# A change to a kernel

A Trainium2 kernel in raw Bass. Each change is traced through the code before it is run; then its result is given, and at the end why.

## The reference

~~~python
import numpy as np
import jax
import jax.numpy as jnp
def _softmax(x, axis=-1):
    return jax.nn.softmax(x, axis=axis)
def _gelu(x):
    return jax.nn.gelu(x, approximate=True)
def _silu(x):
    return jax.nn.silu(x)
def _sigmoid(x):
    return jax.nn.sigmoid(x)
def _layernorm(x, axis=-1, eps=1e-05):
    m = jnp.mean(x, axis=axis, keepdims=True)
    v = jnp.var(x, axis=axis, keepdims=True)
    return (x - m) / jnp.sqrt(v + eps)
def _scatter_add(tgt, idx, src, axis=0):
    return tgt.at[idx].add(src)
def _segment_sum(src, seg, n):
    return jax.ops.segment_sum(src, seg, n)
kernel_name = 'mk_adj_preln_d2_adj_r2_860890'
def setup_inputs(seed: int=0):
    np.random.seed(seed)
    _w = jnp.asarray
    def _rec_inputs():
        import jax
        import jax.numpy as jnp
        _gk = jax.random.key(seed)
        x = -0.0002928 + 1 * jax.random.normal(jax.random.fold_in(_gk, 1), (2048, 256), jnp.float32)
        _a = jax.random.bernoulli(jax.random.fold_in(_gk, 2), 0.0078125, (2048, 2048))
        _a = jnp.logical_or(_a, jnp.swapaxes(_a, -1, -2))
        _a = jnp.logical_or(_a, jnp.eye(2048, dtype=bool))
        _af = _a.astype(jnp.float32)
        _af = _af * jax.random.uniform(jax.random.fold_in(_gk, 3), (2048, 2048), jnp.float32, 0.05, 1)
        adj = _af
        return (x, adj)
    x, adj = _rec_inputs()
    def _L0_gnn_setup():
        import jax, jax.numpy as jnp
        import numpy as np
        N, IN_DIM, OUT_DIM = (4096, 256, 256)
        ALPHA = 0.2
        EPS = 1e-09
        key = jax.random.key(seed)
        k1, k2, k3, k4, k5 = jax.random.split(key, 5)
        feat = jax.random.normal(k1, (N, IN_DIM), dtype=jnp.float32)
        counting_attn = jax.random.uniform(k2, (N, N), dtype=jnp.float32)
        W = jax.random.normal(k3, (IN_DIM, OUT_DIM), dtype=jnp.float32) / np.sqrt(IN_DIM)
        attn_l = jax.random.normal(k4, (OUT_DIM, 1), dtype=jnp.float32) * 0.1
        attn_r = jax.random.normal(k5, (OUT_DIM, 1), dtype=jnp.float32) * 0.1
        return {'feat': feat, 'counting_attn': counting_attn, 'W': W, 'attn_l': attn_l, 'attn_r': attn_r}
    _L0_gnn_all = _L0_gnn_setup()
    _L0_gnn_in = {k: v for k, v in _L0_gnn_all.items() if k in ('W', 'attn_l', 'attn_r')}
    del _L0_gnn_all
    def _L1_gnn_setup():
        import jax, jax.numpy as jnp
        import numpy as np
        N, D_IN, D_ATTN, STEPS, P_NUC, TAU = (2048, 256, 64, 2, 0.9, 1.0)
        LN_EPS = 1e-05
        def _xavier(key, shape):
            fan_in, fan_out = (shape[-2], shape[-1])
            lim = np.sqrt(6.0 / (fan_in + fan_out))
            return jax.random.uniform(key, shape, jnp.float32, -lim, lim)
        def _adj_from_feats(Xa, W1, W2, W3):
            Q = Xa @ W1
            K = Xa @ W3
            logits = Q @ W2 @ K.T / TAU
            idx = jnp.argsort(-logits, axis=1)
            vals = jnp.take_along_axis(logits, idx, axis=1)
            csum = jnp.cumsum(jax.nn.softmax(vals, axis=1), axis=1)
            k_i = jnp.sum(csum < P_NUC, axis=1) + 1
            ranks = jnp.arange(logits.shape[1])[None, :]
            keep_sorted = ranks < k_i[:, None]
            inv = jnp.argsort(idx, axis=1)
            keep = jnp.take_along_axis(keep_sorted, inv, axis=1)
            masked = jnp.where(keep, logits, -jnp.inf)
            return jax.nn.softmax(masked, axis=1)
        key = jax.random.key(seed)
        ks = jax.random.split(key, 9)
        return {'X': jax.random.normal(ks[0], (N, D_IN), jnp.float32), 'S': jax.random.uniform(ks[1], (N, N), jnp.float32), 'W1': _xavier(ks[2], (D_IN, D_ATTN)), 'W2': _xavier(ks[3], (D_ATTN, D_ATTN)), 'W3': _xavier(ks[4], (D_IN, D_ATTN)), 'U1': _xavier(ks[5], (STEPS, D_IN, D_IN)), 'U2': _xavier(ks[6], (STEPS, D_IN, D_IN)), 'U3': _xavier(ks[7], (STEPS, D_IN, D_IN)), 'gamma': jnp.ones((D_IN,), jnp.float32), 'beta': jnp.zeros((D_IN,), jnp.float32)}
    _L1_gnn_all = _L1_gnn_setup()
    _L1_gnn_in = {k: v for k, v in _L1_gnn_all.items() if k in ('W1', 'W2', 'W3', 'U1', 'U2', 'U3', 'gamma', 'beta')}
    del _L1_gnn_all
    return {'x': x, 'adj': adj, 'L0_gnn_W': _L0_gnn_in['W'], 'L0_gnn_attn_l': _L0_gnn_in['attn_l'], 'L0_gnn_attn_r': _L0_gnn_in['attn_r'], 'L1_gnn_W1': _L1_gnn_in['W1'], 'L1_gnn_W2': _L1_gnn_in['W2'], 'L1_gnn_W3': _L1_gnn_in['W3'], 'L1_gnn_U1': _L1_gnn_in['U1'], 'L1_gnn_U2': _L1_gnn_in['U2'], 'L1_gnn_U3': _L1_gnn_in['U3'], 'L1_gnn_gamma': _L1_gnn_in['gamma'], 'L1_gnn_beta': _L1_gnn_in['beta']}
def reference(x, adj, L0_gnn_W, L0_gnn_attn_l, L0_gnn_attn_r, L1_gnn_W1, L1_gnn_W2, L1_gnn_W3, L1_gnn_U1, L1_gnn_U2, L1_gnn_U3, L1_gnn_gamma, L1_gnn_beta):
    import jax
    import jax.numpy as jnp
    def _L0_gnn_ref(feat, counting_attn, W, attn_l, attn_r):
        import jax, jax.numpy as jnp
        import numpy as np
        N, IN_DIM, OUT_DIM = (4096, 256, 256)
        ALPHA = 0.2
        EPS = 1e-09
        h = feat @ W
        a1 = h @ attn_l
        a2 = h @ attn_r
        a = jax.nn.leaky_relu(a1 + a2.T, ALPHA)
        a = a - jnp.max(a, axis=1, keepdims=True)
        nomi = jnp.exp(a) * counting_attn
        deno = jnp.sum(nomi, axis=1, keepdims=True)
        a_nor = nomi / (deno + EPS)
        ret = jax.nn.elu(a_nor @ h)
        return ret
    def _L1_gnn_ref(X, S, W1, W2, W3, U1, U2, U3, gamma, beta):
        import jax, jax.numpy as jnp
        import numpy as np
        N, D_IN, D_ATTN, STEPS, P_NUC, TAU = (2048, 256, 64, 2, 0.9, 1.0)
        LN_EPS = 1e-05
        def _xavier(key, shape):
            fan_in, fan_out = (shape[-2], shape[-1])
            lim = np.sqrt(6.0 / (fan_in + fan_out))
            return jax.random.uniform(key, shape, jnp.float32, -lim, lim)
        def _adj_from_feats(Xa, W1, W2, W3):
            Q = Xa @ W1
            K = Xa @ W3
            logits = Q @ W2 @ K.T / TAU
            idx = jnp.argsort(-logits, axis=1)
            vals = jnp.take_along_axis(logits, idx, axis=1)
            csum = jnp.cumsum(jax.nn.softmax(vals, axis=1), axis=1)
            k_i = jnp.sum(csum < P_NUC, axis=1) + 1
            ranks = jnp.arange(logits.shape[1])[None, :]
            keep_sorted = ranks < k_i[:, None]
            inv = jnp.argsort(idx, axis=1)
            keep = jnp.take_along_axis(keep_sorted, inv, axis=1)
            masked = jnp.where(keep, logits, -jnp.inf)
            return jax.nn.softmax(masked, axis=1)
        n = X.shape[0]
        S = S + jnp.eye(n, dtype=X.dtype)
        Rf = S / jnp.clip(S.sum(axis=1, keepdims=True), 1e-12)
        Rb = S / jnp.clip(S.sum(axis=0), 1e-12)[:, None]
        Xf, Xb, Xa = (X, X, X)
        Z = jnp.zeros_like(X)
        for s in range(STEPS):
            A = _adj_from_feats(Xa, W1, W2, W3)
            Xf = Rf @ Xf
            Xb = Rb @ Xb
            Xa = A @ Xa
            Z = Z + (Xf @ U1[s] + Xb @ U2[s] + Xa @ U3[s])
        Y = X + Z
        mu = Y.mean(axis=-1, keepdims=True)
        var = Y.var(axis=-1, keepdims=True)
        return (Y - mu) / jnp.sqrt(var + LN_EPS) * gamma + beta
    h = jnp.maximum(_layernorm(x, axis=-1), 0.0)
    x = x + _L0_gnn_ref(h, adj, L0_gnn_W, L0_gnn_attn_l, L0_gnn_attn_r)
    h = jnp.maximum(_layernorm(x, axis=-1), 0.0)
    x = x + _L1_gnn_ref(h, adj, L1_gnn_W1, L1_gnn_W2, L1_gnn_W3, L1_gnn_U1, L1_gnn_U2, L1_gnn_U3, L1_gnn_gamma, L1_gnn_beta)
    return x
_drawn_inputs = setup_inputs
def setup_inputs(seed=0):
    import zlib
    import numpy as np
    out = dict(_drawn_inputs(seed))
    spreads = {'L1_gnn_gamma': (1.0, 0.2), 'L1_gnn_beta': (0.0, 0.1)}
    factors = {}
    for name, (base, spread) in spreads.items():
        noise = np.random.default_rng([zlib.crc32(name.encode()), seed]).standard_normal(out[name].shape)
        drawn = base * np.exp(spread * noise) if base else spread * noise
        out[name] = jnp.asarray(drawn.astype(out[name].dtype))
    for name, factor in factors.items():
        out[name] = (out[name] * factor).astype(out[name].dtype)
    return out
~~~

## The kernel

This version passes the check below. Parts that the changes do not touch are left out, as marked.

~~~python
import concourse.bass as bass
import concourse.mybir as mybir
from concourse.alu_op_type import AluOpType as ALU
N = 2048
D = 256
DA = 64
P = 128
NT = N // P
KD = D // P
BANK = 512
NQ = N // BANK
ALPHA = 0.2
EPS_ATT = 1e-9
EPS_LN = 1e-5
P_NUC = 0.9
LOG2_RANGE = 15.0
STEPS = 20
RATIO = [2.0 ** (LOG2_RANGE / 2 ** (k + 1)) for k in range(STEPS)]
LOW_END = (1 - P_NUC) / N * (1 - 1e-5)
COARSE = (5, 8)
FINE = (9, 12)
LIFTS = (2, 4)
MARGIN = 1 + 1e-6
SLOTS = 4
SEG = 64
NSEG = N // SEG
NC = 8 * NSEG
SIDE_FIRST = (4, 3)
FIRST_BETWEEN = ((1, 1, 3, 0), (0, 0, 0, 3))
EARLY = (4, 1)
LIFTS_BEFORE = ({"mix": 1, "spread": 1, "use_mix": 1, "use_spread": 1}, {"mix": 1, "second": 4})
PLACES = ((3, 3, 16), (0, 0, 8))
CHECK_EARLY = 2
H2_FIRST = 6
OUT_PARTS = ((0, NT // 2 - 1), (NT // 2 - 1, NT - 2), (NT - 2, NT))
def staggered(items):
    tasks = []
    for i in range(len(items) + 2):
        for lag, what in enumerate(("", "turn_", "use_")):
            if 0 <= i - lag < len(items):
                kind, t = items[i - lag]
                tasks.append((what + kind, t))
    return tasks
def order_of_step(step):
    side = [("spread" if step == 0 else "second", t) for t in range(NT)]
    first, side = side[:SIDE_FIRST[step]], side[SIDE_FIRST[step]:]
    first = staggered(first) if step == 0 else first
    tasks = []
    if step == 0:
        tasks += [("xt", q) for q in range(6)] + [("gk", 0), ("gk", 1), ("xt", 6), ("xt", 7), ("gk", 2), ("gk", 3)]
    for t, n in zip(range(SLOTS), FIRST_BETWEEN[step]):
        tasks += [("logits", t)] + first[:n]
        first = first[n:]
    tasks += first
    for a in range(0, NT, 2):
        logits = [("logits", t + SLOTS) for t in (a, a + 1) if t + SLOTS < NT]
        mixes = [("mix", a), ("mix", a + 1)]
        now, side = side[:2], side[2:]
        for logit in logits[:1]:
            tasks.insert(len(tasks) - EARLY[step], logit)
        tasks += [("flip", a), ("flip", a + 1)] + logits[1:]
        if step == 0:
            if a == NT - 2:
                tasks += mixes + [("turn_" + k, t) for k, t in mixes] + [("next_gk", NQ - 1)]
                tasks += [("use_" + k, t) for k, t in mixes]
            else:
                tasks += staggered(mixes + now)
            if a == NT - 4:
                tasks += [("next_gk", q) for q in range(NQ - 1)]
        else:
            tasks += mixes[:1] + now[:1] + mixes[1:] + now[1:]
    assert not side
    return tasks
ORDER = [order_of_step(0), order_of_step(1)]
def scalar_order(step):
    tasks, lifts = [], []
    order = list(ORDER[step])
    for t in range(0, NT - SLOTS, 2):
        order.remove(("logits", t + SLOTS))
        order.insert(order.index(("flip", t)) + 1, ("logits", t + SLOTS))
    for kind, t in order:
        if kind in LIFTS_BEFORE[step]:
            for _ in range(LIFTS_BEFORE[step][kind]):
                if lifts:
                    tasks.append(lifts.pop(0))
                    if lifts and lifts[0][0] == "steer":
                        tasks.append(lifts.pop(0))
        if kind == "flip" and t % 2 == 0:
            tasks += lifts
            lifts = []
        tasks.append((kind, t))
        if kind == "logits" and t % 2 and t > 1:
            q = t // 2
            tasks.append(("lift_from", q))
# ... lines 95 to 97 left out
def coarse_units(q, coarse, first):
    units = [("begin", q)]
    for k in range(first, coarse):
        units += [("probe", 2 * q, k), ("probe", 2 * q + 1, k)]
        units += [("compare", q, k), ("factor", q, k), ("move", q, k)]
    return units
def search_units(step):
    coarse, lifts = COARSE[step], LIFTS[step]
    pairs = NT // 2
    units = [("max", 0), ("max", 1)]
    ahead = coarse_units(0, coarse, 0)
    units += ahead[:6] + [("max", 2)] + ahead[6:11] + [("max", 3)] + ahead[11:]
    for q in range(pairs):
        units += [("collect", 2 * q), ("collect", 2 * q + 1), ("resolve", q)]
# ... lines 112 to 116 left out
        before, check, after = PLACES[step]
# ... lines 118 to 121 left out
    def __init__(self, sem):
        self.sem, self.n = sem, 0
    def on(self, ins, by=1):
        self.n += by
        ins.then_inc(self.sem, by)
        return self.n
def build(nc, x, adj, W, attn_l, attn_r, W1, W2, W3, U1, U2, U3, gamma, beta, out):
    from contextlib import ExitStack
    f32 = mybir.dt.float32
    ACT = mybir.ActivationFunctionType
    AX = mybir.AxisListType.X
    adjT_dram = nc.dram_tensor("adjT_scratch", [NT, P, NT * P], f32, kind="Internal").ap()
    x1_dram = nc.dram_tensor("x1_scratch", [P, NT * D], f32, kind="Internal").ap()
    rows = lambda ap: ap.rearrange("(t p) d -> p t d", p=P)
    with ExitStack() as ctx:
        def sb(name, shape):
            return ctx.enter_context(nc.sbuf_tensor(name, shape, f32))
        def sem(name):
            return ctx.enter_context(nc.semaphore(name))
# ... lines 141 to 143 left out
        XT = sb("XT", [P, KD, N])
# ... lines 145 to 186 left out
        lost_any = ctx.enter_context(nc.sbuf_tensor("lost_any", [P, NT], mybir.dt.int32))
        arena = sb("arena", [P, 33792])
        at = [0]
        def view(words):
            v = arena[:, at[0]:at[0] + words]
            at[0] += words
            return v
# ... lines 194 to 210 left out
        lifted = ctx.enter_context(nc.sbuf_tensor("lifted", [P, 4 * D], f32))
# ... lines 212 to 215 left out
        at[0] = 0
        V = view(NT * 2 * D).rearrange("p (t d) -> p t d", t=NT)
        V3 = view(NT * D).rearrange("p (t d) -> p t d", t=NT)
        GT = view(N)
        KT = view(N // 2)
        E = view(SLOTS * N).rearrange("p (s n) -> p s n", s=SLOTS)
        AT = view(2 * N).rearrange("p (s n) -> p s n", s=2)
        ST = view(2 * N).rearrange("p (s n) -> p s n", s=2)
        nat = view(2 * D).rearrange("p (s n) -> p s n", s=2)
        natT = view(2 * D).rearrange("p (s n) -> p s n", s=2)
        yA = view(2 * 2 * D).rearrange("p (s n) -> p s n", s=2)
        x1r = arena[:, 0:NT * D]
        top8, sum2, sum4 = (st6[:].rearrange("p a b -> p (a b)")[:, 32 * i:32 * i + 32].rearrange("p (s n) -> p s n", s=2)
                            for i in range(3))
        cut = yt
        gam = arena[:, NT * D:NT * D + D]
        bet = arena[:, NT * D + D:NT * D + 2 * D]
        nth, aim, above, signs, rest, nlift0, nlift1, side_of = off1, off2, deno, rden, sm, sm2, rsum, csum
        junk = mbuf[:].bitcast(mybir.dt.uint8).rearrange("p (s n) -> p s n", s=2)
        junk2 = ctx.enter_context(nc.sbuf_tensor("junk2", [P, 2, NC], mybir.dt.uint8))
        Lp = ctx.enter_context(nc.psum_tensor("Lp", [P, NQ, BANK], f32))
        pr = ctx.enter_context(nc.psum_tensor("pr", [P, 2, BANK], f32))
        tr = ctx.enter_context(nc.psum_tensor("tr", [P, 2, BANK], f32))
# ... lines 239 to 251 left out
        exp_set = sem("exp_set")
        att_set = sem("att_set")
        rsum_set = sem("rsum_set")
        colacc_set = sem("colacc_set")
        adjq_full, adjq_free = sem("adjq_full"), sem("adjq_free")
        attq_full, attq_free = sem("attq_full"), sem("attq_free")
        tr_full, tr_free = sem("tr_full"), sem("tr_free")
        pr_full, pr_free = sem("pr_full"), sem("pr_free")
        l_full, l_free = sem("l_full"), sem("l_free")
        max_set = sem("max_set")
        keep_set = sem("keep_set")
        lift_set = sem("lift_set")
        lost_set, any_set = sem("lost_set"), sem("any_set")
        slow_done = sem("slow_done")
        rz_set = sem("rz_set")
        ym_set, ee_set, x1_set = sem("ym_set"), sem("ee_set"), sem("x1_set")
        y_set = sem("y_set")
        eye_set = sem("eye_set")
        inv_set = sem("inv_set")
        xb_set = sem("xb_set")
        out_set = sem("out_set")
        vec_done, act_done, pool_done = sem("vec_done"), sem("act_done"), sem("pool_done")
        TR_H = 0
        TR_W1 = TR_H + NT // 2
        TR_X = TR_W1 + 1
        PR_WL = 0
        PR_A2 = PR_WL + 1
        PR_W12 = PR_A2 + NQ
        PR_H2 = PR_W12 + 1
        PR_Y = PR_H2 + NT
        PR_CS = PR_Y + NT
        PR_GK = PR_CS + 1
        Y_KINDS = (("use_mix", "use_spread"), ("mix", "second"))
        uses = {"xt": (1, 0, 0), "gk": (0, 2, 0), "next_gk": (0, 2, 0), "logits": (0, 0, 0), "flip": (4, 0, 0), "mix": (0, 1, 0), "turn_mix": (1, 0, 0), "use_mix": (0, 1, 1),
                "spread": (0, 1, 0), "turn_spread": (1, 0, 0), "use_spread": (0, 2, 1), "second": (0, 1, 1)}
        TRU, PRU, YU = {}, {}, {}
        ntr, npr, ny = TR_X, PR_GK, 0
        for step in range(2):
            for kind, t in ORDER[step]:
                key = (step, kind, t)
                TRU[key], PRU[key], YU[key] = ntr, npr, ny
                a, b, c = uses[kind] if (step == 0 or kind != "mix") else (0, 1, 1)
                ntr, npr, ny = ntr + a, npr + b, ny + c
        GK_DONE = [PRU[(0, "gk", NQ - 1)] + 2, PRU[(0, "next_gk", NQ - 1)] + 2]
        LN_PARTS = ((0, NT), (0, NT - 4), (NT - 4, NT), (0, NT - 2), (NT - 2, NT))
        items = [(k, t) for k, t in ORDER[0] if k in ("mix", "spread")]
        y_parts = [(s, k, t) for s in range(2) for k, t in ORDER[s] if k in Y_KINDS[s]]
        panels = [(s, k, t) for s in range(2) for k, t in ORDER[s] if k in ("spread", "second")]
        CHECK_BEFORE, seen = [], 0
        for s in range(2):
            for kind, t in ORDER[s]:
                if kind == "flip" and t % 2 == 0:
                    seen = s * NT // 2 + t // 2 + 1
                    for m in range(max(0, len(CHECK_BEFORE) - CHECK_EARLY), len(CHECK_BEFORE)):
                        CHECK_BEFORE[m] = seen
                if kind in Y_KINDS[s]:
                    CHECK_BEFORE.append(seen)
        block = ctx.enter_context(nc.Block())
        @block.sync
        def _(sp):
            sp.dma_start(We[:, :, 0:D], rows(W)).then_inc(w0_in, 16)
            for i, a in enumerate((attn_l, attn_r)):
                sp.dma_start(albc[:, i, :],
                             a.rearrange("d o -> o d").to_broadcast([P, D])).then_inc(w0_in, 16)
            for i in range(4):
                part = slice(i * NT // 4, (i + 1) * NT // 4)
                sp.dma_start(Xb[:, part, :], rows(x)[:, part, :]).then_inc(x_in[i], 16)
            def load_adj(t):
                if t >= 3:
                    u = t - 2
                    sp.wait_ge(att_set, u)
                    sp.wait_ge(rsum_set, u)
                    sp.wait_ge(colacc_set, u)
                    sp.wait_ge(adjq_full, 4 * u)
                sp.dma_start(adjn[:, t % 3, :], adj[t * P:(t + 1) * P, :]).then_inc(adj_in[t % 3], 16)
            load_adj(0)
            sp.dma_start(W1s[:], rows(W1)).then_inc(w1_in, 16)
            sp.dma_start(W2s[:], W2).then_inc(w1_in, 16)
            for i in range(2):
                sp.dma_start(W3s[:, :, i, :], rows(W3)).then_inc(w1_in, 16)
            for s in range(2):
                sp.dma_start(U12s[:, :, s, 0:D], rows(U1[s])).then_inc(w1_in, 16)
                sp.dma_start(U12s[:, :, s, D:2 * D], rows(U2[s])).then_inc(w1_in, 16)
                sp.dma_start(U3s[:, :, s * D:(s + 1) * D], rows(U3[s])).then_inc(w1_in, 16)
            load_adj(1)
            load_adj(2)
            for t in range(NT):
                sp.wait_ge(eye_set, t + 1)
                sp.dma_start(adjT_dram[t], adjT[:, t % 2, :]).then_inc(adjT_out[t % 2], 16)
                if t + 3 < NT:
                    load_adj(t + 3)
            sp.wait_ge(x1_set, NT)
            sp.dma_start(x1_dram, Xb[:].rearrange("p t d -> p (t d)")).then_inc(x1_out, 16)
            for s in range(2):
                sp.wait_ge(adjT_out[s], 16 * NT // 2)
            sp.wait_ge(h_set, 2 * NT)
            sp.wait_ge(pr_free, PR_CS + 1)
            for n, panel in enumerate(panels):
                if n >= 2:
                    sp.wait_ge(pr_full, PRU[panels[n - 2]] + 1)
                sp.dma_start(ST[:, n % 2, :], adjT_dram[panel[2]]).then_inc(st_in[n % 2], 16)
            sp.wait_ge(pr_full, PRU[panels[-1]] + 1)
            sp.wait_ge(x1_out, 16)
            sp.dma_start(gam, gamma.rearrange("(o d) -> o d", o=1).to_broadcast([P, D])).then_inc(x1_in, 16)
            sp.dma_start(bet, beta.rearrange("(o d) -> o d", o=1).to_broadcast([P, D])).then_inc(x1_in, 16)
            sp.dma_start(x1r, x1_dram).then_inc(x1_in, 16)
            for first, end in OUT_PARTS:
                sp.wait_ge(out_set, end)
                sp.dma_start(rows(out)[:, first:end, :], Xb[:, first:end, :]).then_inc(y_out, 16)
            sp.wait_ge(y_out, 16 * len(OUT_PARTS))
        @block.gpsimd
        def _(pool):
            done = Tally(pool_done)
            n = done.on(nc.gpsimd.memset(ident[:], 0.0))
            nc.gpsimd.memset(ones[:], 1.0).then_inc(consts_set, 1)
            pool.wait_ge(pool_done, n)
            nc.gpsimd.affine_select(out=ident[:], in_=ident[:], compare_op=ALU.not_equal, fill=1.0, base=0,
                                    pattern=[[-1, P]], channel_multiplier=1).then_inc(consts_set, 1)
            for t in range(NT):
                pool.wait_ge(adj_in[t % 3], 16 * (t // 3 + 1))
                if t == 0:
                    nc.gpsimd.tensor_copy(colacc[:], adjn[:, 0, :]).then_inc(colacc_set, 1)
                else:
                    pool.wait_ge(colacc_set, t)
                    nc.gpsimd.tensor_tensor(out=colacc[:], in0=colacc[:], in1=adjn[:, t % 3, :],
                                            op=ALU.add).then_inc(colacc_set, 1)
                pool.wait_ge(adjq_free, 4 * (t + 1))
                own = adjT[:, t % 2, t * P:(t + 1) * P]
                nc.gpsimd.tensor_tensor(out=own, in0=own, in1=ident[:], op=ALU.add).then_inc(eye_set, 1)
            pool.wait_ge(x1_out, 16)
            pool.wait_ge(h_set, 2 * NT)
            n = done.on(nc.gpsimd.tensor_copy(Xb[:], Xn[:]))
            checks = 0
            for m, (s, kind, t) in enumerate(y_parts):
                while checks < CHECK_BEFORE[m]:
                    pool.wait_ge(lost_set, checks + 1)
                    one = slice(checks, checks + 1)
                    nc.gpsimd.partition_all_reduce(lost_any[:, one], lost_pair[:, one], P,
                                                   bass.bass_isa.ReduceOp.max).then_inc(any_set, 1)
                    checks += 1
                    if checks == NT:
                        pool.wait_ge(x1_in, 48)
                        for t in range(NT):
                            nc.gpsimd.tensor_tensor(out=x1r[:, t * D:(t + 1) * D], in0=x1r[:, t * D:(t + 1) * D],
                                                    in1=bet, op=ALU.add).then_inc(xb_set, 1)
                pool.wait_ge(pool_done, n)
                pool.wait_ge(pr_free, PRU[(s, kind, t)] + 1)
                halves = 1 if kind in ("mix", "use_mix") else 2
                for i in range(halves):
                    add = nc.gpsimd.tensor_tensor(out=Xb[:, t, :], in0=Xb[:, t, :],
                                                  in1=yA[:, m % 2, i * D:(i + 1) * D], op=ALU.add)
                    if i < halves - 1:
                        n = done.on(add)
                        pool.wait_ge(pool_done, n)
                add.then_inc(y_set, 1)
                if m + 1 < len(y_parts):
                    pool.wait_ge(y_set, m + 1)
        @block.scalar
        def _(act):
            done = Tally(act_done)
            def copy(out_, in_, scale=1.0):
                return nc.scalar.activation(out_, in_, ACT.Copy, scale=scale)
            def roots(n):
                a, b = LN_PARTS[n]
                act.wait_ge(var_set, n + 1)
                nc.scalar.activation(sd[:, a:b], ve[:, a:b], ACT.Sqrt).then_inc(sqrt_set, 1)
            def normalise(t):
                nc.scalar.activation(Xn[:, t, :], Xb[:, t, :], ACT.Relu, bias=nmr[:, t:t + 1],
                                     scale=rstd[:, t:t + 1]).then_inc(h_set, 1)
            def flipped(n, q):
                act.wait_ge(tr_full, n + 1)
                copy(XT[:, :, q * 2 * P:(q + 1) * 2 * P],
                     tr[:, n % 2, :].rearrange("p (c n) -> p c n", c=KD)).then_inc(tr_free, 1)
            def a2_row(q):
                n = PR_A2 + q
                act.wait_ge(pr_full, n + 1)
                copy(a2bc[:, q * BANK:(q + 1) * BANK], pr[:, n % 2, :]).then_inc(pr_free, 1)
            def h2_rows(t):
                n = PR_H2 + t
                act.wait_ge(pr_full, n + 1)
                copy(h2[:, t, 0:D], pr[:, n % 2, 0:D]).then_inc(pr_free, 1)
# ... lines 433 to 446 left out
            act.wait_ge(tr_full, TR_W1 + 1)
            copy(W1T, tr[0:DA, TR_W1 % 2, 0:D]).then_inc(tr_free, 1)
            act.wait_ge(pr_full, PR_W12 + 1)
            w12 = pr[:, PR_W12 % 2, 0:KD * DA].rearrange("p (c n) -> p c n", c=KD)
            copy(W12[:, :, 0, :], w12)
            copy(W12[:, :, 1, :], w12).then_inc(pr_free, 1)
            def weights(t):
                if t >= 2:
                    act.wait_ge(attq_full, 4 * (t - 1))
                if t == 0:
                    act.wait_ge(pr_free, PR_A2 + NQ)
                    act.wait_ge(nm_set, 1)
                nc.scalar.activation(att[:, t % 2, :], a2bc[:], ACT.Exp, bias=off1[:, t:t + 1])
                nc.scalar.activation(att2[:, t % 2, :], a2bc[:], ACT.Exp, bias=off2[:, t:t + 1],
                                     scale=ALPHA).then_inc(exp_set, 1)
            def adj_rows(t):
                act.wait_ge(adj_in[t % 3], 16 * (t // 3 + 1))
                if t >= 2:
                    act.wait_ge(rsum_set, t - 1)
                nc.scalar.activation(junk[:, t % 2, :], adjn[:, t % 3, :], ACT.Copy,
                                     accum_out=rsum[:, t:t + 1]).then_inc(rsum_set, 1)
            def elu_exp(t):
                act.wait_ge(ym_set, t + 1)
                nc.scalar.activation(tA[:, t % 2, :], tA[:, t % 2, :], ACT.Exp).then_inc(ee_set, 1)
# ... lines 471 to 501 left out
            for step in range(2):
                moved = 0
                for task in scalar_order(step):
                    kind, t = task[0], task[1]
                    if kind in ("lift_from", "lift", "steer"):
# ... lines 507 to 514 left out
                        if kind == "lift":
                            e = E[:, t % SLOTS, :]
                            act.wait_ge(act_done, max(moved, done.n - 1))
                            done.on(nc.scalar.activation(lifted[:, 0, :], e, ACT.Relu, bias=nth[:, t:t + 1],
                                                         accum_out=above[:, t:t + 1]))
                            act.wait_ge(act_done, max(moved, done.n - 1))
                            done.on(nc.scalar.activation(lifted[:, 1, :], e, ACT.Sign, bias=nth[:, t:t + 1],
                                                         accum_out=signs[:, t:t + 1]))
# ... lines 523 to 560 left out
                    if kind in ("gk", "next_gk"):
# ... lines 562 to 570 left out
                        part = slice(half * DA, (half + 1) * DA)
                        copy(KT[part, col * BANK:(col + 1) * BANK], pr[part, (v + 1) % 2, :]).then_inc(pr_free, 1)
                    if kind == "logits":
                        if g == 0:
# ... lines 575 to 581 left out
                    if kind == "flip":
                        for q in range(4):
                            act.wait_ge(tr_full, u + q + 1)
                            copy(AT[:, t % 2, q * BANK:(q + 1) * BANK], tr[:, (u + q) % 2, :]).then_inc(tr_free, 1)
                    if kind == "spread" or kind == "mix" and step == 0:
                        k = items.index((kind, t))
# ... lines 588 to 590 left out
                        copy(nat[:, k % 2, :], pr[:, v % 2, 0:D],
                             rz[:, t:t + 1] if kind == "mix" else 1.0).then_inc(pr_free, 1)
                    if kind in ("turn_mix", "turn_spread"):
                        k = items.index((kind[5:], t))
                        act.wait_ge(tr_full, u + 1)
                        where = XT[:, :, t * P:(t + 1) * P] if kind == "turn_mix" else \
                            natT[:, k % 2, :].rearrange("p (c n) -> p c n", c=KD)
                        copy(where, tr[:, u % 2, 0:D].rearrange("p (c n) -> p c n", c=KD)).then_inc(tr_free, 1)
                    if kind in Y_KINDS[step] and m >= 2:
                        act.wait_ge(y_set, m - 1)
# ... lines 601 to 628 left out
        def _(pe):
            pe.wait_ge(consts_set, 2)
            def ring(free, n, depth=2):
                if n >= depth:
                    pe.wait_ge(free, n - depth + 1)
            def flip_rows(base, h_base, q):
                n = base + q
                pe.wait_ge(h_set, h_base + 2 * q + 2)
                ring(tr_free, n)
                for i in range(2):
                    for c in range(KD):
                        last = nc.tensor.transpose(tr[:, n % 2, (2 * c + i) * P:(2 * c + i + 1) * P],
                                                   Xn[:, 2 * q + i, c * P:(c + 1) * P], ident[:])
                last.then_inc(tr_full, 1)
            def a2_row(q):
                n = PR_A2 + q
                pe.wait_ge(wl_set, 2)
                pe.wait_ge(tr_free, TR_H + 2 * q + 2)
                ring(pr_free, n)
                for c in range(KD):
                    last = nc.tensor.matmul(pr[:, n % 2, :], wrb[:, c, :], XT[:, c, q * BANK:(q + 1) * BANK],
                                            start=c == 0, stop=c == KD - 1)
                last.then_inc(pr_full, 1)
            pe.wait_ge(wl_set, 1)
            for c in range(KD):
                last = nc.tensor.matmul(pr[:, PR_WL % 2, c * P:(c + 1) * P], wlb[:, c, :], ident[:],
# ... lines 655 to 661 left out
            a2_row(3)
            pe.wait_ge(w1_in, 16 * 10)
            ring(tr_free, TR_W1)
            for c in range(KD):
                last = nc.tensor.transpose(tr[0:DA, TR_W1 % 2, c * P:(c + 1) * P], W1s[:, c, :], ident[:])
            last.then_inc(tr_full, 1)
            pe.wait_ge(tr_free, TR_W1 + 1)
            ring(pr_free, PR_W12)
            for c in range(KD):
# ... lines 671 to 680 left out
            def adj_flip(t, q):
                n = 4 * t + q
                if n < 2:
                    pe.wait_ge(tr_free, TR_W1 + 1)
                pe.wait_ge(adj_in[t % 3], 16 * (t // 3 + 1))
                ring(adjq_free, n)
                for i in range(4):
                    j = (4 * q + i) * P
                    last = nc.tensor.transpose(tr[:, n % 2, i * P:(i + 1) * P], adjn[:, t % 3, j:j + P], ident[:])
                last.then_inc(adjq_full, 1)
            def att_flips(t):
                pe.wait_ge(att_set, t + 1)
                for q in range(4):
                    n = 4 * t + q
                    ring(attq_free, n, 4)
                    for i in range(4):
                        j = (4 * q + i) * P
                        last = nc.tensor.transpose(Lp[:, q, i * P:(i + 1) * P], att[:, t % 2, j:j + P], ident[:])
                    last.then_inc(attq_full, 1)
            def product(n, panel, right, width):
                ring(pr_free, n)
                for j in range(NT):
                    last = nc.tensor.matmul(pr[:, n % 2, 0:width], panel[:, j * P:(j + 1) * P], right[:, j, 0:width],
                                            start=j == 0, stop=j == NT - 1)
                last.then_inc(pr_full, 1)
            for q in range(4):
                adj_flip(0, q)
            att_flips(0)
            for t in range(NT):
                if 0 < t < NT - 1:
                    att_flips(t + 1)
                n = PR_Y + t
                pe.wait_ge(attq_free, 4 * (t + 1))
                if t == 0:
                    pe.wait_ge(pr_free, PR_Y)
                ring(pr_free, n)
                for j in range(NT):
                    if t + 1 < NT and j % 4 == 2:
                        adj_flip(t + 1, j // 4)
                    last = nc.tensor.matmul(pr[:, n % 2, 0:D], attT[:, t % 2, j * P:(j + 1) * P], h2[:, j, 0:D],
                                            start=j == 0, stop=j == NT - 1)
                last.then_inc(pr_full, 1)
                if t == 0:
                    att_flips(1)
            pe.wait_ge(adjq_free, 4 * NT)
            pe.wait_ge(colacc_set, NT)
            ring(pr_free, PR_CS)
            for j in range(NT):
                last = nc.tensor.matmul(pr[:, PR_CS % 2, j:j + 1], colacc[:, j * P:(j + 1) * P], ones[:, 0:1],
                                        start=True, stop=True)
            last.then_inc(pr_full, 1)
            np_ = [0]
            for step in range(2):
                for kind, t in ORDER[step]:
                    key = (step, kind, t)
                    u, v = TRU[key], PRU[key]
                    g = step * NT + t
                    if kind == "xt":
                        flip_rows(u - t, NT, t)
                    if kind in ("gk", "next_gk"):
                        pe.wait_ge(tr_free, TRU[(0, "xt", 2 * t + 1)] + 1 if kind == "gk" else TRU[(0, "turn_mix", 4 * t + 3)] + 1)
                        for i, w in enumerate((W12, W3s)):
                            ring(pr_free, v + i)
                            for c in range(KD):
                                last = nc.tensor.matmul(pr[:, (v + i) % 2, :], w[:, c, :, :].rearrange("p a b -> p (a b)"),
                                                        XT[:, c, t * BANK:(t + 1) * BANK],
                                                        start=c == 0, stop=c == KD - 1)
                            last.then_inc(pr_full, 1)
                    if kind == "logits":
                        if g:
                            pe.wait_ge(l_free, g)
                        if t == 0:
                            pe.wait_ge(pr_free, GK_DONE[step])
                        for q in (0, 2, 1, 3):
                            part = slice(q // 2 * DA, (q // 2 + 1) * DA)
                            last = nc.tensor.matmul(Lp[:, q, :], GT[part, t * P:(t + 1) * P],
                                                    KT[part, q % 2 * BANK:(q % 2 + 1) * BANK],
                                                    start=True, stop=True)
                        last.then_inc(l_full, 1)
                    if kind == "flip":
                        pe.wait_ge(keep_set, g + 1)
                        for q in range(4):
                            ring(tr_free, u + q)
                            for i in range(4):
                                j = (4 * q + i) * P
                                last = nc.tensor.transpose(tr[:, (u + q) % 2, i * P:(i + 1) * P],
                                                           E[:, t % SLOTS, j:j + P], ident[:])
                            last.then_inc(tr_full, 1)
                    if kind == "mix":
                        pe.wait_ge(tr_free, TRU[(step, "flip", t)] + 4)
                        product(v, AT[:, t % 2, :], V3 if step else Xn, D)
                    if kind == "spread":
                        pe.wait_ge(st_in[np_[0] % 2], 16 * (np_[0] // 2 + 1))
                        product(v, ST[:, np_[0] % 2, :], Xn, D)
                        np_[0] += 1
                    if kind == "second":
                        pe.wait_ge(pr_free, PRU[(0, "use_spread", NT - 1)] + 2)
                        pe.wait_ge(st_in[np_[0] % 2], 16 * (np_[0] // 2 + 1))
                        product(v, ST[:, np_[0] % 2, :], V, 2 * D)
                        np_[0] += 1
                    if kind in ("turn_mix", "turn_spread"):
                        product_key = (0, kind[5:], t)
                        k = items.index(product_key[1:])
                        pe.wait_ge(pr_free, PRU[product_key] + 1)
                        ring(tr_free, u)
                        for c in range(KD):
                            last = nc.tensor.transpose(tr[:, u % 2, c * P:(c + 1) * P], nat[:, k % 2, c * P:(c + 1) * P],
                                                       ident[:])
                        last.then_inc(tr_full, 1)
                    if kind in ("use_mix", "use_spread"):
                        turn = "turn_" + kind[4:]
                        k = items.index((kind[4:], t))
                        pe.wait_ge(tr_free, TRU[(0, turn, t)] + 1)
                        for s in range(1 if kind == "use_mix" else 2):
                            ring(pr_free, v + s)
                            for c in range(KD):
                                if kind == "use_mix":
                                    left, right = XT[:, c, t * P:(t + 1) * P], U3s[:, c, :]
                                else:
                                    left, right = natT[:, k % 2, c * P:(c + 1) * P], U12s[:, c, s, :]
                                last = nc.tensor.matmul(pr[:, (v + s) % 2, :], left, right,
# ... lines 802 to 804 left out
        def _(dve):
            done = Tally(vec_done)
            def link(ins):
                done.on(ins)
                dve.wait_ge(vec_done, done.n)
            def stats(tiles, ready=None):
                for t in tiles:
                    if ready:
                        ready(t)
                    n = done.on(nc.vector.bn_stats(st6[:, t, :], Xb[:, t, :]))
                    if t > tiles[0]:
                        dve.wait_ge(vec_done, n - 1)
                        n = done.on(nc.vector.bn_aggr(mv[:, t - 1, :], st6[:, t - 1, :]))
                dve.wait_ge(vec_done, done.n)
                link(nc.vector.bn_aggr(mv[:, tiles[-1], :], st6[:, tiles[-1], :]))
            def scales(n, shift=True):
                a, b = LN_PARTS[n]
                part = slice(a, b)
                nc.vector.tensor_scalar(out=ve[:, part], in0=mv[:, part, 1], scalar1=EPS_LN, scalar2=None,
                                        op0=ALU.add).then_inc(var_set, 1)
                dve.wait_ge(sqrt_set, n + 1)
                link(nc.vector.reciprocal(y0[:, part], sd[:, part]))
# ... lines 827 to 831 left out
                if shift:
                    nc.vector.scalar_tensor_tensor(out=nmr[:, part], in0=mv[:, part, 0], scalar=-1.0,
                                                   in1=rstd[:, part], op0=ALU.mult, op1=ALU.mult).then_inc(norm_set, 1)
            dve.wait_ge(w0_in, 48)
            for i in range(2):
# ... lines 837 to 865 left out
            def elu_parts(t):
                n = PR_Y + t
                dve.wait_ge(pr_full, n + 1)
                if t >= 2:
                    dve.wait_ge(ee_set, t - 1)
                nc.vector.tensor_scalar(out=tA[:, t % 2, :], in0=pr[:, n % 2, 0:D], scalar1=rden[:, t:t + 1],
                                        scalar2=0.0, op0=ALU.mult, op1=ALU.min).then_inc(ym_set, 1)
                nc.vector.tensor_scalar(out=tB[:, t % 2, :], in0=pr[:, n % 2, 0:D], scalar1=rden[:, t:t + 1],
                                        scalar2=0.0, op0=ALU.mult, op1=ALU.max).then_inc(pr_free, 1)
            def residual(t):
                dve.wait_ge(ee_set, t + 1)
                dve.wait_ge(pr_free, PR_Y + t + 1)
                link(nc.vector.scalar_tensor_tensor(out=tB[:, t % 2, :], in0=tA[:, t % 2, :], scalar=-1.0,
                                                    in1=tB[:, t % 2, :], op0=ALU.add, op1=ALU.add))
                nc.vector.tensor_tensor(out=Xb[:, t, :], in0=Xb[:, t, :], in1=tB[:, t % 2, :],
                                        op=ALU.add).then_inc(x1_set, 1)
                dve.wait_ge(x1_set, t + 1)
                stats(range(t, t + 1))
# ... lines 884 to 920 left out
            def bisect(i, first, unread, rows_of):
                two = slice(2 * i, 2 * i + 2)
                with dve.Fori(first, STEPS, 1) as k:
# ... lines 924 to 932 left out
                    nc.vector.tensor_scalar(out=fs[:, two], in0=cs[:, two], scalar1=ups[:, bass.ds(k, 1)],
                                            scalar2=downs[:, bass.ds(k, 1)], op0=ALU.mult,
                                            op1=ALU.add).then_inc(slow_done, 1)
                    dve.wait_ge(slow_done, 4)
                    nc.vector.tensor_tensor(out=th[:, two], in0=th[:, two], in1=fs[:, two],
                                            op=ALU.mult).then_inc(slow_done, 1)
                    dve.wait_ge(slow_done, 5)
            def take(i, flags):
                two = slice(2 * i, 2 * i + 2)
                dve.sem_clear(slow_done)
                nc.vector.tensor_scalar(out=fs[:, two], in0=flags[:, two], scalar1=0.0, scalar2=None,
                                        op0=ALU.is_equal).then_inc(slow_done, 1)
                dve.wait_ge(slow_done, 1)
                nc.vector.tensor_tensor(out=cut[:, two], in0=cut[:, two], in1=fs[:, two],
                                        op=ALU.mult).then_inc(slow_done, 1)
                dve.wait_ge(slow_done, 2)
                nc.vector.tensor_tensor(out=cut[:, two], in0=cut[:, two], in1=th[:, two],
                                        op=ALU.max).then_inc(slow_done, 1)
                dve.wait_ge(slow_done, 3)
            def whole_rows(i):
                two = slice(2 * i, 2 * i + 2)
                dve.sem_clear(slow_done)
                nc.vector.tensor_scalar(out=Ts[:, two], in0=Zs[:, two], scalar1=P_NUC, scalar2=None,
                                        op0=ALU.mult).then_inc(slow_done, 1)
                nc.vector.tensor_scalar(out=th[:, two], in0=Zs[:, two], scalar1=LOW_END * RATIO[0], scalar2=None,
                                        op0=ALU.mult).then_inc(slow_done, 1)
                dve.wait_ge(slow_done, 2)
                bisect(i, 0, lambda t: junk[:, t % 2, :], lambda t: E[:, t % SLOTS, :])
                take(i, lost)
# ... lines 962 to 964 left out
            for step in range(2):
                coarse = COARSE[step]
                probed, compared, factored, moved = {}, {}, {}, {}
                for unit in search_units(step):
# ... lines 969 to 985 left out
                    if kind == "probe":
                        e = E[:, i % SLOTS, :]
                        dve.wait_ge(vec_done, max(moved[i // 2], junk_free[i % 2]))
                        probed[i // 2] = junk_free[i % 2] = done.on(nc.vector.scalar_tensor_tensor(
                            out=junk[:, i % 2, :], in0=e, scalar=th[:, i:i + 1], in1=e, op0=ALU.is_gt, op1=ALU.mult,
                            accum_out=Ms[:, i:i + 1]))
                    if kind == "fine":
                        c = cand[:, i % 2, :]
                        dve.wait_ge(vec_done, max(moved[i // 2], junk2_free[i % 2]))
                        probed[i // 2] = junk2_free[i % 2] = done.on(nc.vector.scalar_tensor_tensor(
                            out=junk2[:, i % 2, :], in0=c, scalar=th[:, i:i + 1], in1=c, op0=ALU.is_gt, op1=ALU.mult,
# ... lines 997 to 1013 left out
                    if kind == "collect":
# ... lines 1015 to 1021 left out
                        for half in range(2):
                            e = E[:, i % SLOTS, half * N // 2:(half + 1) * N // 2]
                            dve.wait_ge(vec_done, max(junk_free))
                            masked = done.on(nc.vector.scalar_tensor_tensor(
                                out=mbuf[:], in0=e, scalar=hi[:, i:i + 1], in1=e, op0=ALU.is_le, op1=ALU.mult,
# ... lines 1027 to 1046 left out
                    if kind == "finish":
# ... lines 1048 to 1088 left out
                        for t in (2 * i, 2 * i + 1):
                            c = cand[:, t % 2, :]
                            junk2_free[t % 2] = done.on(nc.vector.scalar_tensor_tensor(
                                out=junk2[:, t % 2, :], in0=c, scalar=cut[:, t:t + 1], in1=c, op0=ALU.is_ge,
                                op1=ALU.mult, accum_out=Ms[:, t:t + 1]))
                        dve.wait_ge(vec_done, max(junk2_free))
                        link(nc.vector.scalar_tensor_tensor(out=eighth[:, two], in0=Ms[:, two], scalar=MARGIN,
                                                            in1=Ts[:, two], op0=ALU.mult, op1=ALU.is_lt))
# ... lines 1097 to 1099 left out
                    if kind == "check":
# ... lines 1101 to 1103 left out
                        with dve.If(any_lost > 0):
                            dve.wait_ge(vec_done, max(cut_set, *junk2_free))
                            bisect(i, FINE[step], lambda t: junk2[:, t % 2, :], lambda t: cand[:, t % 2, :])
                            take(i, eighth)
                            with dve.If(any_lost > 1):
                                dve.wait_ge(vec_done, max(junk_free))
                                whole_rows(i)
                    if kind == "keep":
# ... lines 1112 to 1118 left out
            def finished(n):
                a, b = LN_PARTS[n]
                stats(range(a, b), lambda t: dve.wait_ge(y_set, YU[(1, "mix", t)] + 1))
                scales(n, shift=False)
                dve.wait_ge(x1_in, 48)
                for t in range(a, b + 1):
# ... lines 1125 to 1128 left out
                    if t > a:
                        dve.wait_ge(xb_set, t)
                        dve.wait_ge(vec_done, n - (t < b))
                        nc.vector.scalar_tensor_tensor(
                            out=Xb[:, t - 1, :], in0=Xb[:, t - 1, :], scalar=rstd[:, t - 1:t],
                            in1=x1r[:, (t - 1) * D:t * D], op0=ALU.mult, op1=ALU.add).then_inc(out_set, 1)
            finished(3)
            finished(4)
_INS = ["x", "adj", "L0_gnn_W", "L0_gnn_attn_l", "L0_gnn_attn_r", "L1_gnn_W1", "L1_gnn_W2", "L1_gnn_W3",
        "L1_gnn_U1", "L1_gnn_U2", "L1_gnn_U3", "L1_gnn_gamma", "L1_gnn_beta"]
def kernel(**inputs):
# ... lines 1140 to 1144 left out
    for name in _INS:
        a = np.ascontiguousarray(inputs[name])
        arrays[f"in_{name}"] = a
        args.append(nc.dram_tensor(f"in_{name}", a.shape, mybir.dt.from_np(a.dtype), kind="ExternalInput").ap())
    out = nc.dram_tensor("out", (N, D), mybir.dt.float32, kind="ExternalOutput").ap()
# ... lines 1150 to 1153 left out
~~~

## The check

Each version is built for the chip and then run in the instruction-level simulator with its race detector on. The run must end, and the outputs must be finite and agree with the reference within bounds. A version can fail by a data race, a semaphore race, a deadlock, NaN or inf, wrong values, a read of memory that it has not written, or a refusal by the build. The simulator fills memory that was never written with NaN and refuses most reads of bytes that still belong to an earlier tile.

## Change 1, to the kernel above

~~~diff
--- before.py
+++ after.py
@@ -25,10 +25,10 @@
 SEG = 64
 NSEG = N // SEG
 NC = 8 * NSEG
-SIDE_FIRST = (4, 3)
-FIRST_BETWEEN = ((1, 1, 3, 0), (0, 0, 0, 3))
-EARLY = (4, 1)
-LIFTS_BEFORE = ({"mix": 1, "spread": 1, "use_mix": 1, "use_spread": 1}, {"mix": 1, "second": 4})
+SIDE_FIRST = (4, 4)
+FIRST_BETWEEN = ((1, 1, 3, 0), (0, 0, 0, 4))
+EARLY = (2, 1)
+LIFTS_BEFORE = ({"mix": 1, "spread": 1, "use_mix": 1, "use_spread": 1}, {"mix": 1, "second": 3})
 PLACES = ((3, 3, 16), (0, 0, 8))
 CHECK_EARLY = 2
 H2_FIRST = 6
@@ -282,7 +282,8 @@
         PR_CS = PR_Y + NT
         PR_GK = PR_CS + 1
         Y_KINDS = (("use_mix", "use_spread"), ("mix", "second"))
-        uses = {"xt": (1, 0, 0), "gk": (0, 2, 0), "next_gk": (0, 2, 0), "logits": (0, 0, 0), "flip": (4, 0, 0), "mix": (0, 1, 0), "turn_mix": (1, 0, 0), "use_mix": (0, 1, 1),
+        uses = {"xt": (1, 0, 0), "gk": (0, 2, 0), "next_gk": (0, 2, 0), "logits": (0, 0, 0), "flip": (4, 0, 0),
+                "mix": (0, 1, 0), "turn_mix": (1, 0, 0), "use_mix": (0, 1, 1),
                 "spread": (0, 1, 0), "turn_spread": (1, 0, 0), "use_spread": (0, 2, 1), "second": (0, 1, 1)}
         TRU, PRU, YU = {}, {}, {}
         ntr, npr, ny = TR_X, PR_GK, 0
@@ -297,15 +298,17 @@
         items = [(k, t) for k, t in ORDER[0] if k in ("mix", "spread")]
         y_parts = [(s, k, t) for s in range(2) for k, t in ORDER[s] if k in Y_KINDS[s]]
         panels = [(s, k, t) for s in range(2) for k, t in ORDER[s] if k in ("spread", "second")]
-        CHECK_BEFORE, seen = [], 0
+        CHECK_BEFORE, seen, sides = [], 0, 0
         for s in range(2):
             for kind, t in ORDER[s]:
                 if kind == "flip" and t % 2 == 0:
                     seen = s * NT // 2 + t // 2 + 1
-                    for m in range(max(0, len(CHECK_BEFORE) - CHECK_EARLY), len(CHECK_BEFORE)):
+                    for m in range(len(CHECK_BEFORE) - min(CHECK_EARLY, sides), len(CHECK_BEFORE)):
                         CHECK_BEFORE[m] = seen
+                    sides = 0
                 if kind in Y_KINDS[s]:
                     CHECK_BEFORE.append(seen)
+                    sides += kind in ("use_spread", "second")
         block = ctx.enter_context(nc.Block())
         @block.sync
         def _(sp):
@@ -738,7 +741,8 @@
                     if kind == "xt":
                         flip_rows(u - t, NT, t)
                     if kind in ("gk", "next_gk"):
-                        pe.wait_ge(tr_free, TRU[(0, "xt", 2 * t + 1)] + 1 if kind == "gk" else TRU[(0, "turn_mix", 4 * t + 3)] + 1)
+                        whole = ("xt", 2 * t + 1) if kind == "gk" else ("turn_mix", 4 * t + 3)
+                        pe.wait_ge(tr_free, TRU[(0,) + whole] + 1)
                         for i, w in enumerate((W12, W3s)):
                             ring(pr_free, v + i)
                             for c in range(KD):
~~~

### Trace

1. Hunks in order.
 - Constants: `SIDE_FIRST` step 1 goes 3→4 and `FIRST_BETWEEN[1]` goes to (0,0,0,4). `EARLY[0]` goes 4→2, and `LIFTS_BEFORE[1]["second"]` goes 4→3. These move tasks on PE (Lp, pr, tr, ST) and on ScalarE (lifts, yA).
 - `uses`: the dictionary's first line is broken over two lines, with the same entries.
 - `CHECK_BEFORE`: a `sides` counter limits how many y parts have their check pulled forward. This touches `lost_set`, `any_set`, `y_set`, `x1_in`.
 - `gk` wait: the key is held in `whole`.

2. Step 1 task list. `side` is second 0..15, `first` takes 0..3, and 12 remain. The loop `zip(range(SLOTS), FIRST_BETWEEN[step])` gives logits 0, 1, 2, 3, then second 0..3, and `first` is empty.
 - a=0: logits 4 goes in at len-1, before second 3. Then flip 0, flip 1, logits 5, mix 0, second 4, mix 1, second 5.
 - a=6: second 10 and 11 are taken.
 - a=10: second 14 and 15 are taken, with logits 14 inserted before second 13.
 - a=12 and a=14: no logits, `now` is empty, and only flips and mixes remain.

 `assert not side` holds, since 12 = 6 pairs.

3. Step 0 with EARLY 2. The staggered first four end in turn_spread 3, use_spread 2, use_spread 3. Logits 4 therefore lands before use_spread 2. At a=2 the tail is turn_spread 5, use_spread 4, use_spread 5, and logits 6 lands before use_spread 4. The last insertion is logits 14 at a=10. Can PE stall there for ever? It waits `pe.wait_ge(l_free, g)`; for logits 4 that is ScalarE's logits 3, an earlier ScalarE task. For logits 6 it is logits 5, placed on ScalarE after flip 1, which is earlier again. ScalarE takes logits 4 only after flip 0, because `order.insert(order.index(("flip", t)) + 1, ...)` moves it, so slot E[0] is reused after its flips. Later issue on PE only weakens what held with 4.

4. Do the ring numbers still agree between engines? `TRU`, `PRU`, `YU` are counted along `ORDER`, and PE walks `ORDER`. ScalarE walks `scalar_order`, whose printed part moves only logits, and logits has uses (0,0,0). Moving second 3 shifts the pr and y counts for everyone from the same table, so the tr and pr sequences are met in one order.

5. PE for the moved second 3. It waits `st_in[np_[0] % 2]`: np_ is 19, so slot 1 and value 16·10. SP loads panel n=19 after `pr_full` of panel 17, which is second 1 and earlier on PE. `panels` keeps second 0..15 in the same sequence, so slot parity and counts stand. V is complete by `pe.wait_ge(pr_free, PRU[(0, "use_spread", NT - 1)] + 2)`. Logits 4 precedes second 3 but shares no bank with it (Lp against pr).

6. CHECK_BEFORE, step 0.
 - Flip 0: four use_spread seen, sides=4, and the last two (use_spread 2, 3) go to 1.
 - Flip 2: the tail is use_mix 0, use_mix 1, use_spread 4, use_spread 5, sides=2, and the last two are raised as before.
 - Flip 12: the tail is use_spread 14 and 15, raised to 7.
 - Flip 14: the block before it holds use_mix 12 and 13 only, so sides=0. `range(len, len)` is empty and those two stay at 7, where they used to be 8.
 - use_mix 14 and 15 get 8.

 Values never fall, and Pool's `while checks < CHECK_BEFORE[m]` still runs all checks.

7. Does the later check 8 close a cycle? Pool must first finish use_mix 12 and 13. ScalarE does those before flip 14, so nothing there waits for keep 14. Could a lift queued before them wait for VectorE beyond its pair 7 check? Pair 7's lifts are queued after logits 15 in the a=10 block, and before flip 12 the remainder is flushed by `tasks += lifts`. None remains for the a=12 block. The y wait of use_mix 13 is `y_set` of use_spread 15, which follows check 7, not 8. No cycle.

8. CHECK_BEFORE, step 1. At flip 0, sides=4 (reset at step 0's flip 14, then second 0..3), so second 2 and 3 take value 9. ScalarE's copy for second 3 waits `act.wait_ge(y_set, m - 1)`, which is second 1's addition and lies before check 9. So ScalarE reaches flip 0 without needing keep. At flip 2, mix 1 and second 5 are raised, and they need only mix 0 and second 4. At flip 12, mix 11 and second 15 are raised to 15, needing mix 10 and second 14. Each time at most two parts are held, equal to yA's two slots.

9. Flip 14 in step 1: the block before is mix 12, mix 13, sides=0, nothing raised. Check 16 runs before mix 14. Its `pool.wait_ge(x1_in, 48)` needs SP past `pr_full` of second 15, a PE task at a=10, long issued. `any_set` is incremented before that wait, so VectorE's keep 14 is not held by the load. The mix 12 and 13 additions depend on keep 12 and 13 only. With the old rule this block, now without a second, would have been pulled too; the new one does not pull it.

10. Does x1r over V clash? x1r is words 0..4095, and gam and bet are 4096..4607, all inside V (8192 words). PE's only printed readers of V are the seconds, and SP waits `PRU[panels[-1]] + 1` with second 15 last. mix 12..15 read V3, which starts at 8192. No overlap.

11. Final rows. `finished` waits `YU[(1, "mix", t)] + 1` for row t. Is second t always earlier? Second 15 is at a=10, mix 15 at a=14; second 4 at a=0, mix 4 at a=4; second 0..3 come before everything. Pool serialises parts by `pool.wait_ge(y_set, m + 1)`, so the count covers both additions. The Trainium skill warns that consecutive Pool instructions do not order the cores; that wait supplies the order.

12. Lifts with 3 per second: before flip 0 the seconds may pop 4·3=12, the same as 3·4 earlier. In later blocks it is 1+3+1+3=8 instead of 10, and what is left is flushed at the flip. The set and order of lifts are the same; only their place among copies changes. `act.wait_ge(act_done, max(moved, done.n - 1))` follows the emitted order. The bodies of lift_from and steer, parts of `scalar_order`, and the check placement in `search_units` are left out, so their waits cannot be confirmed.

13. `whole`: `(0,) + ("xt", 2t+1)` and `(0,) + ("turn_mix", 4t+3)` are the old keys. For t=3, turn_mix 15 precedes next_gk 3 in the list. `uses` has the same twelve kinds.

14. Weighing. No printed line yields a race or a cycle. The riskiest new piece is check 16 and its x1 load after mix 13. It is closed by SP's wait on the last panel's `pr_full`, by second 15 sitting at a=10, and by two yA slots covering each raised pair. Residual doubt lies in the unprinted lift waits. The forecast is that the version passes.

Verdict before the run: it passes the check (chance of passing: 87 in 100).

### Result

The version gave wrong values.

~~~text
output 0 (2048, 256): relative error 7.551e-02 (under 2e-2 is asked for); farthest at (1854, 204): 3.768563747406006 for 1.7462376356124878
~~~

## Trying a fix

The message gives a relative error of 7.551e-02, farthest at row 1854, which is row 62 of tile 14. Pool's outer loop `for m, (s, kind, t) in enumerate(y_parts)` holds an inner `for t in range(NT)` under `if checks == NT`. That loop leaves t at 15. Before the change, check 16 ran at the part `second` 15, where 15 was the right value. `SIDE_FIRST = (4, 4)` moves that part to a=10. The `sides` rule then no longer pulls the check forward at flip 14, so it runs before `mix` 14. That part is added to `Xb[:, 15, :]`, so tile 14 lacks it and tile 15 has one too many. The repair must keep the part's t. A separate name for the inner loop does so wherever check 16 falls.

~~~diff
--- before.py
+++ after.py
@@ -395,6 +395,6 @@
                     if checks == NT:
                         pool.wait_ge(x1_in, 48)
-                        for t in range(NT):
-                            nc.gpsimd.tensor_tensor(out=x1r[:, t * D:(t + 1) * D], in0=x1r[:, t * D:(t + 1) * D],
+                        for r in range(NT):
+                            nc.gpsimd.tensor_tensor(out=x1r[:, r * D:(r + 1) * D], in0=x1r[:, r * D:(r + 1) * D],
                                                     in1=bet, op=ALU.add).then_inc(xb_set, 1)
                 pool.wait_ge(pool_done, n)
~~~

With `r` in the inner loop, `mix` 14 waits for its own `pr_free` count and is added to tile 14, and tile 15 receives only its own parts. The sixteen additions to `x1r` and their `xb_set` counts are unchanged. The wait for `mix` 14 becomes an earlier one, and `finished(4)` still waits for its `y_set` count, so no new race or cycle appears. A second fault in left-out lines is a small risk. Chance of passing: 96 in 100.

The patched version passed the check.

The pass confirms that the rebinding of `t` was the fault and that no second one lay behind it for this check; the patched version was not run on a chip. The new name `r` cures it: `mix` 14 reaches its own tile. It adds no wait and gives up no part of the change. Pool's other inner loops use `i`, so that block shows no other place to mend.

## Why change 1 failed

The deciding rule is Python's scoping: an inner `for` rebinds the name that the outer loop set, and the lines after it, `PRU[(s, kind, t)]` and `Xb[:, t, :]`, read the new value when the program is built. The passing kernel was protected by coincidence: its check 16 fell on a part whose own `t` was already 15. The built program adds to the wrong tile, so a chip would compute wrong values too.

The trace in hindsight. Step 9 found the place: "Check 16 runs before mix 14". It followed semaphores and never read on with the value of `t` after the inner loop; no step treated `for t in range(NT)` as a rebinding.

Step 11 says that "the count covers both additions". The count does cover them, but it does not prove their destination: for tile 14 one of the two went elsewhere. Step 14 named check 16 as the riskiest piece and closed it on ordering alone.

Step 9 also compared the new block with the old rule applied to it, "would have been pulled too". It did not compare it with the part that stood there in the passing kernel. Working m=62 by hand would have given 15 for `t` instead of 14.

To carry over. When a change moves the trip on which a nested, conditionally run build loop executes, check whether it rebinds an outer loop variable that is read afterwards. Run that trip by hand, with the old and the new value.
